# A change to a kernel

A Trainium2 kernel in raw Bass. Each change is traced through the code before it is run; then its result is given, and at the end why.

## The inputs

From the reference program:

~~~python
kernel_name = 'mk_conv_preact_d2_conv_nchw64_r2_ae7098'
~~~

The reference program's inputs, by name, type and shape:

~~~text
x: float32 [32, 32, 96, 96]
L0_conv_fc0_w: float32 [6, 32]
L0_conv_fc0_b: float32 [6]
L0_conv_fc1_w: float32 [6, 32]
L0_conv_fc1_b: float32 [6]
L0_conv_w1: float32 [6, 32, 1, 3, 3]
L0_conv_b1: float32 [6, 32]
L0_conv_w2: float32 [6, 32, 1, 3, 3]
L0_conv_b2: float32 [6, 32]
L1_conv_w_in: float32 [170, 32]
L1_conv_dw_k: float32 [170, 1, 3, 3]
L1_conv_fft_filter: float32 [170, 1, 1, 8, 5]
L1_conv_w_out: float32 [32, 85]
~~~

## The kernel

This version passes the check below. Parts that the changes do not touch are left out, as marked.

~~~python
from contextlib import ExitStack
import numpy as np
import concourse.bass as bass
from concourse import mybir
F32 = mybir.dt.float32
I32 = mybir.dt.int32
ALU = mybir.AluOpType
ACT = mybir.ActivationFunctionType
AX = mybir.AxisListType
P = 128
B, C, H, W = 32, 32, 96, 96
E, K = 6, 3
IMG = P // C
G = B // IMG
PX = H * W
WP = W + 2
TAPS = [(dy, dx) for dy in range(3) for dx in range(3)]
NT = len(TAPS)
GN_EPS = 1e-5
NBLK = 3
RO = H // NBLK
RH = RO + 2
RI = RO + 4
Q = 4
J = C // Q
GB = 2
NGRP = B // GB
NSET = B * J
GJ = GB * J
KX = 3 * RI
# ... lines 31 to 33 left out
XF = C * NBLK * WP
NXIN = 2
JH = J // 2
# ... lines 37 to 51 left out
def conv2_pattern():
    a = np.zeros((3, 3, RO, 3, RH))
    for e in range(3):
        for dy in range(3):
            for r in range(RO):
                a[e, dy, r, e, r + dy] = 1
    return a.reshape(9, RO * M1).astype(np.float32)
def constant_rows():
# ... lines 60 to 73 left out
    return np.tile(v.reshape(12, 1, NBLK * WP), (1, C, 1)).reshape(12, XF).astype(np.float32)
def spread_rows():
    s = np.zeros((GJ, 3, K1))
    s[:, 0, :KX] = 1
    s[:, 1, KX:BIAS0] = 1
    s[0, 2, BIAS0:] = 1
    return s.reshape(GJ, 3 * K1).astype(np.float32)
GATE = ["msum", "mean", "d", "dsum", "dd", "dv", "vsum", "veps", "mx",
# ... lines 82 to 87 left out
NG = len(GATE)
NORM = ["msum", "mean", "d", "dd", "dv", "vsum", "veps", "rstd", "nmr"]
NN = len(NORM)
def experts_part(nc, x, fc0_w, fc0_b, fc1_w, fc1_b, w1, b1, w2, b2, x1, norm2):
# ... lines 92 to 98 left out
    tri_c = inl(np.tile(np.tril(np.ones((E, E)), -1).reshape(1, E, E), (GB, 1, 1)), "lower_first")
    slot_c = inl(np.tile(np.arange(E).reshape(1, E), (GB, 1)), "numbers")
    tab2 = nc.dram_tensor("conv2_tables", [E * RH, T2W], F32, kind="Internal")
    xv = x.rearrange("b (f j) (k r) w -> b f r (j k) w", f=Q, k=NBLK)
    x1v = x1.ap().rearrange("g (b f j) (k r w) -> (g b) f r (j k) w", b=IMG, f=Q, k=NBLK, r=RO)
    n2v = norm2.ap().rearrange("g (b f j) t -> (g b) j f t", b=IMG, f=Q)
    with ExitStack() as ctx:
        def sb(name, shape, dt=F32):
            return ctx.enter_context(nc.sbuf_tensor(name, shape, dt))
        def sem(name):
            return ctx.enter_context(nc.semaphore(name))
# ... lines 110 to 152 left out
        ps1 = ctx.enter_context(nc.psum_tensor("ps1", [P, 4, 512], F32))
        ps2 = ctx.enter_context(nc.psum_tensor("ps2", [P, 2, 512], F32))
        pgA = ctx.enter_context(nc.psum_tensor("pgA", [P, 512], F32))
        pgB = ctx.enter_context(nc.psum_tensor("pgB", [P, 512], F32))
# ... lines 157 to 159 left out
        NUN = NU1 + NU2
# ... lines 161 to 167 left out
        s_tw = sem("tables2_stored")
        s_xr = [sem(f"x_image_loaded{i}") for i in range(4)]
        s_st = [sem(f"x1_stored{i}") for i in range(4)]
        s_xi = [sem(f"x_rows_ready{i}") for i in range(NXIN)]
# ... lines 172 to 193 left out
        PEG = ["moments", "logits", "rows", "scale", "bias"]
        pe_at = lambda g, name: g * len(PEG) + PEG.index(name) + 1
        NCONST = 4 + E
        NGC = 6 + GB * (2 * Q + 2)
# ... lines 198 to 204 left out
        def rows_of(n):
            return xin[n % NXIN][:, :].rearrange("p (c k w) -> p c k w", c=C, k=NBLK)
        def copy_table(copy, v):
            src = ps1[:, v % 4, :]
            if v < NU1:
                return copy(t1e[0:K1, :, 2 * v:2 * v + 2].rearrange("p c r -> p r c"),
                            src[0:K1, 0:2 * E * C].rearrange("p (r c) -> p r c", r=2))
            h, r = divmod(v - NU1, NU2 // 2)
            return copy(t2s[h][0:M1, :].rearrange("p (c r) -> p r c", r=RO)[:, 4 * r:4 * r + 4, :],
                        src[0:M1, 0:4 * C * 3].rearrange("p (r c) -> p r c", r=4))
        @block.sync
        def _(sp):
# ... lines 217 to 231 left out
            def load_image(n):
                s = n % 4
                if n >= 4:
                    sp.wait_ge(s_st[s], (n // 4) * 16 * Q)
                    sp.wait_ge(s_b1, (n - 3) * J)
                for f in range(Q):
                    sp.dma_start(xres[s][RO * f:RO * f + RO, :, :].rearrange("p j (k w) -> p (j k) w", k=NBLK),
                                 xv[n, f]).then_inc(s_xr[s], 16)
            def store_image(n):
                s = n % 4
                sp.wait_ge(s_ev, (n + 1) * J)
                for f in range(Q):
                    sp.dma_start(x1v[n, f], xres[s][RO * f:RO * f + RO, :, :].rearrange("p j (k w) -> p (j k) w", k=NBLK)
                                 ).then_inc(s_st[s], 16)
            def load_taps2(n):
                sp.wait_ge(s_gd, gate_at(n // GB, "esi"))
                if n < 2:
                    sp.wait_ge(s_tw, 32)
                else:
                    sp.wait_ge(s_c2, (n - 1) * J)
                for s in range(K):
                    e = sp.value_load(esi[n // GB % 2][n % GB:n % GB + 1, s:s + 1], min_val=0, max_val=E - 1)
                    for a, m in ((0, RO), (RO, 2)):
                        sp.dma_start(t2s[n % 2][RH * s + a:RH * s + a + m, :],
                                     tab2.ap()[bass.ds(e * RH + a, m), :]).then_inc(s_t2[n % 2], 16)
# ... lines 257 to 279 left out
            def store_norm(g):
                sp.wait_ge(s_nd, norm_at(g, "nmr"))
                for b in range(GB):
                    sp.dma_start(n2v[g * GB + b], n2t[g % 2][J * b:J * b + J, :, :]).then_inc(s_n2[g % 2], 16)
# ... lines 284 to 307 left out
        def _(pool):
            MS = nc.gpsimd.memset
            MS(w1x[:, :], 1.0).then_inc(s_set, 1)
            MS(xin[0][:, :], 0.0).then_inc(s_set, 1)
            MS(mhalf[:, :], -0.5)
            MS(ones[:, :], 1.0).then_inc(s_set, 1)
            for i in range(3):
                last = MS(hid[i][:, :, :, :], 0.0)
            last.then_inc(s_set, 1)
            pool.wait_ge(s_tpe, NUN)
            MS(xin[1][:, :], 0.0).then_inc(s_set, 1)
            def power(g):
                pool.wait_ge(s_gd, gate_at(g, "veps"))
                nc.gpsimd.tensor_tensor(rstd, veps, mhalf[:, :], ALU.pow).then_inc(s_gq, 1)
            def istd_(g):
                pool.wait_ge(s_gd, gate_at(g, "var"))
                nc.gpsimd.tensor_tensor(istd, var, mhalf[0:GB, 0:1], ALU.pow).then_inc(s_gq, 1)
            def norm_power(g):
                pool.wait_ge(s_nd, norm_at(g, "veps"))
                nc.gpsimd.tensor_tensor(ns[:, 2, :], ns[:, 6, :], mhalf[:, :], ALU.pow).then_inc(s_nq, 1)
            def taps1(n):
                pool.wait_ge(s_gd, gate_at(n // GB, "esi"))
                if n == 0:
                    pool.wait_ge(s_ta, NU1 // 2 + 1)
                    pool.wait_ge(s_td, NU1 // 2)
                es = [pool.value_load(esi[n // GB % 2][n % GB:n % GB + 1, s:s + 1], min_val=0, max_val=E - 1)
                      for s in range(K)]
                scale = rs[n // GB % 2][0:K1, n % GB, :].rearrange("p (f j) -> p f j", f=Q)
                for h in range(2):
                    if n > 0:
                        pool.wait_ge(s_c1, ((n - 1) * J + (h + 1) * JH) * 2)
                    for s in range(K):
                        nc.gpsimd.tensor_tensor(
                            t1s[h][0:K1, :, :, s, :],
                            t1e[0:K1, bass.ds(es[s] * C, C), :].rearrange("p (f j) r -> p f j r", f=Q)[:, :, h * JH:(h + 1) * JH, :],
                            scale[:, :, h * JH:(h + 1) * JH].unsqueeze(3).broadcast_to([K1, Q, JH, RH]),
                            ALU.mult).then_inc(s_t1, 1)
            power(0)
            istd_(0)
            taps1(0)
            for g in range(NGRP):
                if g > 0:
                    norm_power(g - 1)
                if g + 1 < NGRP:
                    power(g + 1)
                taps1(2 * g + 1)
                if g + 1 < NGRP:
                    istd_(g + 1)
                    taps1(2 * g + 2)
            norm_power(NGRP - 1)
        @block.scalar
        def _(act):
            A = nc.scalar.activation
            def gate_noise(g):
                act.wait_ge(s_gd, gate_at(g, "nabs"))
                A(ex[:, 0:E], na[:, 0:E], ACT.Exp).then_inc(s_ga, 1)
                act.wait_ge(s_ga, 3 * g + 1)
                A(ln[:, 0:E], ex[:, 0:E], ACT.Ln, bias=1.0).then_inc(s_ga, 1)
            def gate_softmax(g):
                act.wait_ge(s_gd, gate_at(g, "nmax"))
                A(cexp, gsel, ACT.Exp, bias=nmax).then_inc(s_ga, 1)
            def relu(T, h):
                p, n = 2 * T + h, T // J
                if T % J == 0 and h == 0:
                    act.wait_ge(s_gd, gate_at(n // GB, "sc"))
                if h == 0 and T >= 3:
                    act.wait_ge(s_c2, T - 2)
                act.wait_ge(s_c1, p + 1)
                A(hid[T % 3][0:M1, 2 * h:2 * h + 2, :, 1:1 + W],
                  ps1[0:M1, 2 * h:2 * h + 2, 0:NBLK * W].rearrange("p c (k w) -> p c k w", k=NBLK),
                  ACT.Relu, scale=sc[n // GB % 2][0:M1, n % GB:n % GB + 1]).then_inc(s_rl, 1)
            gdma = lambda o, i: act.dma_start(o, i).then_inc(s_gc, 16)
            with nc.allow_non_contiguous_dma(reason="small gate tables, once"):
                gdma(ident[:, :], eye_c.ap())
                gdma(spread[:, :, :], spread_c.ap().rearrange("p (t m) -> p t m", t=3))
                gdma(msk[:, :], mask_c.ap())
                gdma(tri[:, :, :], tri_c.ap())
                gdma(num[:, :], slot_c.ap())
                gdma(b2s[:, :], b2)
                for b in range(GB):
                    o = slice(J * b, J * b + J)
                    for f in range(Q):
                        gdma(fcx[o, f, 0:E], fc1_w[:, J * f:J * f + J].rearrange("e j -> j e"))
                        gdma(fcx[o, f, E:2 * E], fc0_w[:, J * f:J * f + J].rearrange("e j -> j e"))
                    gdma(fcb[b:b + 1, 0:E], fc1_b.rearrange("(a e) -> a e", a=1))
                    gdma(fcb[b:b + 1, E:2 * E], fc0_b.rearrange("(a e) -> a e", a=1))
            for v in range(0, NUN, 2):
                act.wait_ge(s_tpe, v + 1)
                copy_table(nc.scalar.copy, v).then_inc(s_ta, 1)
            gate_noise(0)
            gate_softmax(0)
            act.wait_ge(s_set, NSET0)
            relu(0, 0)
            relu(0, 1)
            for T in range(NSET):
                g, u = T // GJ, T % GJ
                if T + 1 < NSET:
                    relu(T + 1, 0)
                    relu(T + 1, 1)
                if g + 1 < NGRP and u == 7:
                    gate_noise(g + 1)
                if g + 1 < NGRP and u == 9:
                    gate_softmax(g + 1)
        @block.tensor
        def _(pe):
            MM = nc.tensor.matmul
            def moments(g):
                pe.wait_ge(s_ax, (g + 1) * GJ)
                pe.wait_ge(s_mx, (g + 1) * GB)
                if g > 0:
                    pe.wait_ge(s_gd, gate_at(g - 1, "mx"))
                nc.tensor.transpose(pgA[0:GJ, 0:P], smx[:, :, 0], ident[:, :])
                nc.tensor.transpose(pgA[0:GJ, P:2 * P], smx[:, :, 1], ident[:, :])
                nc.tensor.transpose(pgA[0:GJ, 2 * P:3 * P], mxx[:, :], ident[:, :]).then_inc(s_gp, 1)
            def logits(g):
                pe.wait_ge(s_gd, gate_at(g, "pm"))
                if g >= 2:
                    pe.wait_ge(s_nd, norm_at(g - 2, "dv"))
                for f in range(Q):
                    last = MM(pgB[0:GB, 0:2 * E], pm[:, f, :], fcx[:, f, :], start=(f == 0), stop=(f == Q - 1))
                last.then_inc(s_gp, 1)
            def row_scales(g):
                pe.wait_ge(s_gd, gate_at(g, "dg2"))
                o = pgB[0:K1, 32:32 + GB * C]
                MM(o, spread[:, 0, :], dg[:, 0].rearrange("p a f -> p (a f)"), start=True, stop=False)
                MM(o, spread[:, 1, :], dg[:, 1].rearrange("p a f -> p (a f)"), start=False, stop=False)
                MM(o, spread[:, 2, :], ones[:, :], start=False, stop=True).then_inc(s_gp, 1)
            def scales(g):
                pe.wait_ge(s_gd, gate_at(g, "cofx"))
                MM(pgB[0:M1, 16:16 + GB], cofx[:, :, :].rearrange("p s r -> p (s r)"), ident[0:GB, 0:GB], start=True, stop=True)
                MM(pgB[0:E, 20:20 + GB], cofe[:, :], ident[0:GB, 0:GB], start=True, stop=True).then_inc(s_gp, 1)
            def biases(g):
                pe.wait_ge(s_gd, gate_at(g, "cofeT"))
                for j in range(J):
                    last = MM(pgB[:, 96 + GB * j:96 + GB * j + GB], b2x[:, j].rearrange("p f r -> p (f r)"), cofT[:, :],
                              start=True, stop=True)
                last.then_inc(s_gp, 1)
            def norm_moments(g):
                pe.wait_ge(s_a1, (g + 1) * GJ)
                pe.wait_ge(s_gd, gate_at(min(g + 1, NGRP - 1), "cb"))
                if g == NGRP - 1:
                    pe.wait_ge(s_nd, norm_at(g - 1, "dv"))
                nc.tensor.transpose(pgB[0:GJ, 128:256], sm1[g % 2][:, :, 0], ident[:, :])
                nc.tensor.transpose(pgB[0:GJ, 256:384], sm1[g % 2][:, :, 1], ident[:, :]).then_inc(s_np, 1)
# ... lines 452 to 507 left out
            for T in range(NSET):
# ... lines 509 to 511 left out
                if g + 1 < NGRP:
# ... lines 513 to 519 left out
                    if u == 11:
                        biases(g + 1)
                if g > 0 and u == 3:
                    norm_moments(g - 1)
                conv2(T)
            norm_moments(NGRP - 1)
        @block.vector
        def _(dve):
            TS, TT, STT = nc.vector.tensor_scalar, nc.vector.tensor_tensor, nc.vector.scalar_tensor_tensor
            RED, TC = nc.vector.tensor_reduce, nc.vector.tensor_copy
            by_row = lambda t: t.rearrange("p (f r) -> p f r", f=Q)
            spread_q = lambda t: t.unsqueeze(2).broadcast_to([GJ, Q, RO])
            def x_stats(n, a, e):
                dve.wait_ge(s_xr[n % 4], (n // 4 + 1) * 16 * Q)
                if n >= GB and a == 0 and n % GB == 0:
                    dve.wait_ge(s_gp, pe_at(n // GB - 1, "moments"))
                o = n % GB * J
                for j in range(a, e):
                    nc.vector.bn_stats(bnx[:, o + j, :], xres[n % 4][:, j, :]).then_inc(s_bx, 1)
                for j in range(a, e):
                    dve.wait_ge(s_bx, n * J + j + 1)
                    nc.vector.bn_aggr(smx[:, o + j, :], bnx[:, o + j, :]).then_inc(s_ax, 1)
                if e == J:
                    RED(mxx[:, o:o + J], xres[n % 4][:, :, :], axis=AX.X, op=ALU.max).then_inc(s_mx, 1)
            def step(g, name, ins):
                if gate_at(g, name) > 1:
                    dve.wait_ge(s_gd, gate_at(g, name) - 1)
                ins().then_inc(s_gd, 1)
# ... lines 548 to 575 left out
            def gate_logits(g):
                dve.wait_ge(s_gp, pe_at(g, "rows"))
                step(g, "z", lambda: TT(z, pgB[0:GB, 0:2 * E], fcb[:, :], ALU.add))
                step(g, "g", lambda: STT(gate, z0, 0.2, z0, ALU.mult, ALU.max))
                step(g, "nabs", lambda: STT(minus, z6, -1.0, z6, ALU.mult, ALU.min))
                if g >= 2:
                    dve.wait_ge(s_t1, GB * 2 * K * (g - 1))
                step(g, "rs", lambda: TC(rs[g % 2][0:K1, :, :].rearrange("p b (f j) -> p b j f", f=Q),
                                         pgB[0:K1, 32:32 + GB * C].rearrange("p (b j f) -> p b j f", b=GB, f=Q)))
            def gate_noise(g):
                dve.wait_ge(s_ga, 3 * g + 2)
                step(g, "noise", lambda: STT(noise, z6, 0.0, ln[:, 0:E], ALU.max, ALU.add))
                step(g, "nsum", lambda: RED(nsum, noise, axis=AX.X, op=ALU.add))
                step(g, "nmean", lambda: TS(nmean, nsum, -1.0 / E, None, ALU.mult))
                step(g, "dev", lambda: TS(dev, noise, nmean, None, ALU.add))
                step(g, "sq", lambda: TT(sq, dev, dev, ALU.mult))
                step(g, "ss", lambda: RED(ss, sq, axis=AX.X, op=ALU.add))
                step(g, "var", lambda: TS(var, ss, 1.0 / (E - 1), None, ALU.mult))
# ... lines 594 to 609 left out
            def gate_coef(g):
                dve.wait_ge(s_ga, 3 * g + 3)
                step(g, "csum", lambda: RED(csum, cexp, axis=AX.X, op=ALU.add))
                step(g, "crec", lambda: nc.vector.reciprocal(crec, csum))
                step(g, "cof", lambda: TS(cof, cexp, crec, None, ALU.mult))
                step(g, "hc", lambda: TT(hw[:, 1], hot[:, :, :], cof.unsqueeze(2).broadcast_to([GB, K, E]), ALU.mult))
                step(g, "cofe", lambda: RED(cofe[:, :], hw[:, 1].rearrange("p s e -> p e s"), axis=AX.X, op=ALU.add))
                step(g, "he", lambda: TT(hw[:, 2], hot[:, :, :], num[:, :].unsqueeze(1).broadcast_to([GB, K, E]), ALU.mult))
                step(g, "es", lambda: RED(esf[:, :], hw[:, 2], axis=AX.X, op=ALU.add))
                step(g, "esi", lambda: TC(esi[g % 2][:, :], esf[:, :]))
                step(g, "cofx", lambda: TC(cofx[:, :, :], cof.unsqueeze(2).broadcast_to([GB, K, RH])))
            def gate_scales(g):
                dve.wait_ge(s_gp, pe_at(g, "scale"))
                step(g, "sc", lambda: TC(sc[g % 2][0:M1, :], pgB[0:M1, 16:16 + GB]))
                step(g, "cofeT", lambda: TC(cofT[:, :], pgB[0:E, 20:20 + GB]))
            def gate_bias(g):
                dve.wait_ge(s_gp, pe_at(g, "bias"))
                step(g, "cb", lambda: TC(cb[g % 2][:, :, :].rearrange("p j b -> p (j b)"), pgB[:, 96:96 + GB * J]))
            def nstep(g, name, ins):
                if norm_at(g, name) > 1:
                    dve.wait_ge(s_nd, norm_at(g, name) - 1)
                ins().then_inc(s_nd, 1)
            def norm_moments(g):
                dve.wait_ge(s_np, g + 1)
                m_r, v_r = (pgB[0:GJ, (1 + i) * P:(2 + i) * P] for i in range(2))
                d, dd = nd[:, 0, :], nd[:, 1, :]
                nstep(g, "msum", lambda: RED(ns[:, 0, :], by_row(m_r), axis=AX.X, op=ALU.add))
                nstep(g, "mean", lambda: TS(ns[:, 1, :], ns[:, 0, :], 1.0 / RO, None, ALU.mult))
                nstep(g, "d", lambda: TT(by_row(d), by_row(m_r), spread_q(ns[:, 1, :]), ALU.subtract))
                nstep(g, "dd", lambda: TT(dd, d, d, ALU.mult))
                nstep(g, "dv", lambda: TT(dd, v_r, dd, ALU.add))
                nstep(g, "vsum", lambda: RED(ns[:, 5, :], by_row(dd), axis=AX.X, op=ALU.add))
                nstep(g, "veps", lambda: TS(ns[:, 6, :], ns[:, 5, :], 1.0 / RO, GN_EPS, ALU.mult, ALU.add))
            def norm_rows(g):
                dve.wait_ge(s_nq, g + 1)
                if g >= 2:
                    dve.wait_ge(s_n2[g % 2], g // 2 * 16 * GB)
                nstep(g, "rstd", lambda: TC(n2t[g % 2][:, :, 0], ns[:, 2, :]))
                nstep(g, "nmr", lambda: STT(n2t[g % 2][:, :, 1], ns[:, 1, :], -1.0, ns[:, 2, :], ALU.mult, ALU.mult))
            def x1_bn(T):
                n = T // J
                dve.wait_ge(s_ev, T + 1)
                if T >= 2:
                    dve.wait_ge(s_a1, T - 1)
                nc.vector.bn_stats(bn1[:, T % 2, :], xres[n % 4][:, T % J, :]).then_inc(s_b1, 1)
            def x1_aggr(T):
                g = T // GJ
                dve.wait_ge(s_b1, T + 1)
                if g >= 2 and T % GJ == 0:
                    dve.wait_ge(s_np, g - 1)
                nc.vector.bn_aggr(sm1[g % 2][:, T % GJ, :], bn1[:, T % 2, :]).then_inc(s_a1, 1)
            for v in range(1, NUN, 2):
                dve.wait_ge(s_tpe, v + 1)
                copy_table(TC, v).then_inc(s_td, 1)
            dve.wait_ge(s_gc, 16 * NGC)
            dve.wait_ge(s_set, NSET0)
            TC(b2x[:, :, :, :].rearrange("p j f r -> p f j r"),
               b2s[:, :].rearrange("p (f j) -> p f j", f=Q).unsqueeze(3).broadcast_to([E, Q, J, RO]))
            for n in range(GB):
                x_stats(n, 0, J)
            gate_moments(0)
            gate_pool(0)
            gate_logits(0)
            gate_noise(0)
            gate_choose(0)
            gate_coef(0)
            gate_scales(0)
            gate_bias(0)
            for T in range(NSET):
                n, g, u = T // J, T // GJ, T % GJ
                if u == 0:
                    dve.wait_ge(s_gd, gate_at(g, "cb"))
                dve.wait_ge(s_c2, T + 1)
                STT(xres[n % 4][:, T % J, :], ps2[:, T % 2, 0:NBLK * W], cb[g % 2][:, T % J, n % GB:n % GB + 1],
                    xres[n % 4][:, T % J, :], ALU.add, ALU.add).then_inc(s_ev, 1)
                if g + 1 < NGRP:
                    if u < 4:
                        x_stats(2 * g + 2 + u // 2, u % 2 * 4, u % 2 * 4 + 4)
                    if u == 4:
                        gate_moments(g + 1)
                    if u == 5:
                        gate_pool(g + 1)
                    if u == 6:
                        gate_logits(g + 1)
                    if u == 7:
                        gate_noise(g + 1)
                    if u == 8:
                        gate_choose(g + 1)
                    if u == 9:
                        gate_coef(g + 1)
                    if u == 10:
                        gate_scales(g + 1)
                    if u == 11:
                        gate_bias(g + 1)
                if T >= 1:
                    x1_bn(T - 1)
                if T >= 2:
                    x1_aggr(T - 2)
                if g > 0 and u == 3:
                    norm_moments(g - 1)
                if g > 0 and u == 4:
                    norm_rows(g - 1)
            x1_bn(NSET - 1)
            x1_aggr(NSET - 2)
            x1_aggr(NSET - 1)
            norm_moments(NGRP - 1)
            norm_rows(NGRP - 1)
HID = 85
H2 = 2 * HID
T8 = 8
SR = T8
NS = H // SR
NPAIR = W // (2 * T8)
SPX = SR * W
NF = T8 // 2 + 1
NPR = W // T8
NPC = (H // T8) * NPR
NQUAD = 4
NPQ = NPC // NQUAD
PXQ = PX // NQUAD
NV = T8 * T8
NT4 = 44
NCH = 2 * NT4
NCOL = 2 * NCH
NTAPC = NV + 4 * T8 + 4
NPAIRC = NTAPC // 2
SETS = [3, 3, 3, 3, 3, 3, 2, 2]
NSETS = len(SETS)
CUT = [sum(SETS[:s]) for s in range(NSETS + 1)]
SLOTS = max(SETS)
PADR = NPR + 1
PATCHPAD = PADR * PADR
RUN = 4 * SLOTS * PATCHPAD
EDGE = PADR + 1
WSTEP = 4
NW = NPQ // WSTEP
SIDE_SHIFT = [-PADR, PADR, -1, 1]
CORNER_SHIFT = [-PADR - 1, PADR - 1, -PADR + 1, PADR + 1]
def channels_at(h, odd):
    out_half = h ^ odd
    first = NT4 * out_half + odd
    return first, len(range(first, min(NT4 * out_half + NT4, HID), 2))
def cas_table():
    m = np.arange(T8)
    turn = (m[:, None, None, None] * m[None, None, :, None] + m[None, :, None, None] * m[None, None, None, :]) % T8
    a = 2 * np.pi * turn / T8
    return (np.cos(a) + np.sin(a)).reshape(T8, T8, T8 * T8)
def tap_columns():
    cas = cas_table()
    a = np.zeros((NT, NTAPC, T8 * T8))
    def put(q, tap, r, c):
        if 0 <= r < T8 and 0 <= c < T8:
            a[tap, q] = cas[:, :, r * T8 + c].reshape(-1) / (T8 * T8)
    for k, (dy, dx) in enumerate(TAPS):
        for r in range(T8):
            for c in range(T8):
                put(r * T8 + c, k, r + dy - 1, c + dx - 1)
        for m in range(T8):
            q = NV + m
            if dy == 0:
                put(q, k, T8 - 1, m + dx - 1)
            if dy == 2:
                put(q + T8, k, 0, m + dx - 1)
            if dx == 0:
                put(q + 2 * T8, k, m + dy - 1, T8 - 1)
            if dx == 2:
                put(q + 3 * T8, k, m + dy - 1, 0)
        q = NV + 4 * T8
        if (dy, dx) == (0, 0):
            put(q, k, T8 - 1, T8 - 1)
        if (dy, dx) == (2, 0):
            put(q + 1, k, 0, T8 - 1)
        if (dy, dx) == (0, 2):
            put(q + 2, k, T8 - 1, 0)
        if (dy, dx) == (2, 2):
            put(q + 3, k, 0, 0)
    return a.reshape(NT, NTAPC * T8 * T8).astype(np.float32)
def cas_twice():
    c = cas_table().reshape(T8 * T8, T8 * T8).T
    return np.tile(c, (2, 2)).astype(np.float32)
def filter_spread():
    s = np.zeros((T8, NF, T8, T8))
    for u in range(T8):
        for v in range(T8):
            m = (-u) % T8
            if v in (0, T8 // 2):
                s[u, v, u, v] += 0.5
                s[m, v, u, v] += 0.5
            elif v < NF:
                s[u, v, u, v] = 1
            else:
                s[m, T8 - v, u, v] = 1
    return np.tile(s.reshape(T8 * NF, T8 * T8), (1, 2)).astype(np.float32)
def border_select():
    s = np.zeros((T8, T8, T8, T8))
    for m in range(T8):
        s[m, 0, 0, m] = 1
        s[m, 1, T8 - 1, m] = 1
        s[m, 2, m, 0] = 1
        s[m, 3, m, T8 - 1] = 1
    for j, (r, c) in enumerate(((0, 0), (T8 - 1, 0), (0, T8 - 1), (T8 - 1, T8 - 1))):
        s[j, 4, r, c] = 1
    return np.tile(s.reshape(NV, NV), (2, 1)).astype(np.float32)
def filter_part(nc, x1, norm2, w_in, dw_k, filt, w_out, out):
    inl = lambda a, name: nc.inline_tensor(np.ascontiguousarray(a, dtype=np.float32), name=name)
    taps_c = inl(tap_columns(), "tap_columns")
    cas_c = inl(cas_twice(), "hartley")
    spread_c = inl(filter_spread(), "filter_spread")
    select_c = inl(border_select(), "border_select")
    eye_c = inl(np.tile(np.eye(NV), (2, 1)), "eye2")
    x1v = x1.ap().rearrange("g (b c) (q t) -> (g b) q c t", b=IMG, q=NQUAD)
    n2v = norm2.ap().rearrange("g (b c) t -> c (g b) t", b=IMG)
    ov = out.rearrange("n c (q h) w -> n q c (h w)", q=NQUAD)
    with ExitStack() as ctx:
        def sb(name, shape):
            return ctx.enter_context(nc.sbuf_tensor(name, shape, F32))
        def sem(name):
            return ctx.enter_context(nc.semaphore(name))
        tbl = sb("channel_tables", [P, NCH, 2 * NV])
        U = sb("hidden_patches", [P, NCH, NPC])
        gt = sb("gated", [P, NT4, NPC])
        be = [sb(f"border{i}", [P, RUN + 2 * EDGE]) for i in range(2)]
        bd = [sb(f"neighbours{i}", [P, RUN]) for i in range(2)]
        ct = [sb(f"channels_first{i}", [P, 2 * 512]) for i in range(2)]
        gl = [sb(f"gelu{i}", [P, SLOTS * NPC]) for i in range(2)]
        xr = [sb(f"x1_image{i}", [P, PXQ]) for i in range(2)]
        xn = sb("x1_normed", [P, PXQ])
        ident = sb("ident2", [P, NV])
        sel = sb("select", [P, NV])
        wi = sb("w_in_t", [P, NCOL])
        wo = sb("w_out_t", [P, 2, C])
        nrm = sb("norm_scale_bias", [P, B, 2])
        ps = ctx.enter_context(nc.psum_tensor("ps", [P, 8, 512], F32))
        NA = NPAIRC - 1
        ta = [gt[0:NT].rearrange("p a b -> p (a b)")[:, 0:NA * P], gl[0][0:NT, 0:P]]
        mid = U.rearrange("p a b -> p (a b)")[:, 0:NPAIRC * NCOL].rearrange("p (j c) -> p j c", c=NCOL)
        cas_s, fh, w_nat = xn[:, 0:P], xn[:, P:P + NCOL], xn[:, 512:512 + H2]
        k_nat, kT = xn[0:NT, 768:768 + H2], xn[0:NT, 1024:1024 + NCOL]
        fT, spr = xn[0:T8 * NF, 1280:1280 + H2], xn[0:T8 * NF, 1536:1536 + P]
        s_c = sem("tables_loaded")
        s_nw = sem("norm_loaded")
        s_ow = sem("w_out_loaded")
        s_z = sem("zeroed")
        s_k = sem("weights_sorted")
        s_f = sem("filter_spread")
        s_fe = sem("filter_copied")
        s_a = sem("taps_done")
        s_ae = sem("taps_filtered")
        s_x = sem("pixels_done")
        s_xe = [sem(f"pixels_copied{i}") for i in range(2)]
        s_xr = [sem(f"x1_loaded{i}") for i in range(2)]
        s_os = [sem(f"out_stored{i}") for i in range(2)]
        s_xn = sem("x1_normed")
        s_w = sem("w_in_done")
        s_we = [sem(f"w_in_copied{i}") for i in range(2)]
        s_p = sem("border_done")
        s_pe = [sem(f"border_copied{i}") for i in range(2)]
        s_b = [sem(f"neighbours_moved{i}") for i in range(2)]
        s_h = sem("hidden_own_done")
        s_y = sem("hidden_done")
        s_g = sem("gelu_done")
        s_m = sem("gated_done")
        s_t = sem("transposed")
        s_te = [sem(f"transposed_copied{i}") for i in range(2)]
        s_wo = sem("w_out_done")
        s_r = sem("residual_added")
        block = ctx.enter_context(nc.Block())
        NMOVE = 4 + 4
        NG = NPAIRC // 2
        GX = ([(slice(2 * j, 2 * (j + min(5, 32 - j)) - 1, 2), j, min(5, 32 - j)) for j in range(0, 32, 5)]
              + [(slice(NV + a, NV + a + 49, 16), 32 + 4 * a, 4) for a in range(4)] + [(slice(NV + 4, NV + 21, 16), 48, 2)])
        NGX = len(GX)
        def need(eng, s, value):
            if value > 0:
                eng.wait_ge(s, value)
        def half(h):
            return slice(NV * h, NV * h + NV)
        def table_columns(e, h):
            cols, _j, _n = GX[e]
            step = h if cols.step == 2 else 8 * h
            return tbl[:, :, cols.start + step:cols.stop + step:cols.step].rearrange("p c q -> p q c")
        def sorted_channels(copy, to, frm):
            for h in range(2):
                for odd in range(2):
                    first, n = channels_at(h, odd)
                    o = to[:, NCH * h:NCH * h + NCH].rearrange("p (y t) -> p y t", y=2)[:, :, odd:odd + 2 * n - 1:2]
                    last = copy(o, frm.rearrange("p (y t) -> p y t", y=2)[:, :, first:first + 2 * n - 1:2])
            return last
        def patches_of(v):
            return v // 3, 4 * (v % 3)
        @block.sync
        def _(sp):
            cdma = lambda o, i: sp.dma_start(o, i).then_inc(s_c, 16)
            def load(n):
                b = n % 2
                need(sp, s_os[b], n // 2 * 16 * NQUAD)
                for q in range(NQUAD):
                    sp.dma_start(xr[b][C * q:C * q + C, :], x1v[n, q]).then_inc(s_xr[b], 16)
            def store(n):
                b = n % 2
                sp.wait_ge(s_r, (n + 1) * NW)
                for q in range(NQUAD):
                    sp.dma_start(ov[n, q], xr[b][C * q:C * q + C, :]).then_inc(s_os[b], 16)
            def move(S):
                b = S % 2
                sp.wait_ge(s_pe[0], S + 1)
                sp.wait_ge(s_pe[1], S + 1)
                need(sp, s_y, 2 * (S - 1))
                for a in range(4):
                    f = EDGE + SIDE_SHIFT[a]
                    sp.dma_start(bd[b][a:P:8, :], be[b][a:P:8, f:f + RUN]).then_inc(s_b[b], 16)
                for j in range(4):
                    f, r = EDGE + CORNER_SHIFT[j], 8 * j + 4
                    sp.dma_start(bd[b][r:P:NV, :], be[b][r:P:NV, f:f + RUN]).then_inc(s_b[b], 16)
            with nc.allow_non_contiguous_dma(reason="small weight tables, once"):
                cdma(fT, filt.rearrange("o a b u v -> (a b u v) o"))
                cdma(spr, spread_c.ap())
                cdma(k_nat, dw_k.rearrange("o a u v -> (a u v) o"))
                cdma(ta[0], taps_c.ap()[:, 0:NA * P])
                cdma(ta[1], taps_c.ap()[:, NA * P:NPAIRC * P])
                cdma(cas_s, cas_c.ap())
                for q in range(NQUAD):
                    cdma(w_nat[C * q:C * q + C, :], w_in.rearrange("o c -> c o"))
                load(0)
                for q in range(NQUAD):
                    sp.dma_start(nrm[C * q:C * q + C, :, :], n2v).then_inc(s_nw, 16)
                sp.wait_ge(s_z, 1)
                for odd in range(2):
                    for x in range(2):
                        out_half = x ^ odd
                        g = NT4 * out_half
                        n = min(NT4, HID - g)
                        sp.dma_start(wo[NV * x:NV * x + n, odd, :], w_out.rearrange("c o -> o c")[g:g + n, :]).then_inc(s_ow, 16)
            sp.dma_start(sel[:, :], select_c.ap()).then_inc(s_ow, 16)
            sp.dma_start(ident[:, :], eye_c.ap()).then_inc(s_ow, 16)
            load(1)
            for k in range(B):
                for s in range(NSETS):
                    move(NSETS * k + s)
                    if s == 1 and k > 0:
                        store(k - 1)
                    if s == 4 and k > 0 and k + 1 < B:
                        load(k + 1)
            store(B - 1)
            for b in range(2):
                sp.wait_ge(s_os[b], B // 2 * 16 * NQUAD)
        @block.gpsimd
        def _(pool):
            MS = nc.gpsimd.memset
            MS(kT, 0.0)
            MS(wi[:, :], 0.0)
            MS(ct[0][:, :], 0.0)
            MS(ct[1][:, :], 0.0)
            MS(wo[:, :, :], 0.0).then_inc(s_z, 1)
            pool.wait_ge(s_z, 1)
            pool.wait_ge(s_c, 16 * 10)
            sorted_channels(nc.gpsimd.tensor_copy, kT, k_nat)
            sorted_channels(nc.gpsimd.tensor_copy, wi, w_nat).then_inc(s_k, 1)
            for i in range(2):
                MS(be[i][:, :], 0.0)
                MS(bd[i][:, :], 0.0)
            MS(tbl[:, :, NV:2 * NV], 0.0).then_inc(s_z, 1)
            pool.wait_ge(s_nw, 16 * NQUAD)
            pool.wait_ge(s_x, 2 * NGX)
            for k in range(B):
                pool.wait_ge(s_xr[k % 2], (k // 2 + 1) * 16 * NQUAD)
                need(pool, s_w, 2 * NW * k)
                o = xn.rearrange("p (k c r w) -> p k c r w", k=3, r=T8, c=NPR)
                i = xr[k % 2].rearrange("p (k r c w) -> p k c r w", k=3, r=T8, c=NPR)
                for r in range(3):
                    last = nc.gpsimd.tensor_scalar(o[:, r], i[:, r], nrm[:, k, 0:1], nrm[:, k, 1:2], ALU.mult, ALU.add)
                last.then_inc(s_xn, 1)
        def w_in_copy(eng, copy, pair, k, v):
            eng.wait_ge(s_w, 2 * (NW * k + v) + pair + 1)
            o = U.rearrange("p c (q n) -> p q n c", q=NQUAD)[:, 2 * pair:2 * pair + 2, WSTEP * v:WSTEP * v + WSTEP, :]
            i = ps[:, 4 + 2 * pair:6 + 2 * pair, 0:WSTEP * NCH].rearrange("p q (n c) -> p q n c", c=NCH)
            copy(o, i).then_inc(s_we[pair], 1)
        def border_copy(eng, copy, part, S):
            b, n = S % 2, SETS[S % NSETS]
            eng.wait_ge(s_p, S + 1)
            need(eng, s_b[b], S // 2 * NMOVE * 16)
            for i in (2 * part, 2 * part + 1):
                o = be[b][:, EDGE:EDGE + RUN].rearrange("p (i u r c) -> p i u r c", i=4, u=SLOTS, r=PADR)
                last = copy(o[:, i, 0:n, 0:NPR, 0:NPR], ps[:, 4 + i, 0:n * NPC].rearrange("p (u r c) -> p u r c", u=n, r=NPR))
            last.then_inc(s_pe[part], 1)
        def transposed_copy(eng, copy, x, k, v):
            j, r = NW * k + v, slice(NV * x, NV * x + NT4)
            eng.wait_ge(s_t, j + 1)
            need(eng, s_wo, j - 1)
            copy(ct[j % 2][r, :], ps[r, 0:2, :].rearrange("p a b -> p (a b)")).then_inc(s_te[x], 1)
        @block.scalar
        def _(act):
            A = nc.scalar.activation
            act.wait_ge(s_z, 2)
            for e in range(NGX):
                act.wait_ge(s_x, 2 * e + 1)
                n = GX[e][2]
                nc.scalar.copy(table_columns(e, 0), ps[:, 2 * (e % 2), 0:n * NCH].rearrange("p (q c) -> p q c", c=NCH)).then_inc(s_xe[0], 1)
            def gelu(S, odd):
                n = SETS[S % NSETS] * NPC
                act.wait_ge(s_y, 2 * S + odd + 1)
                need(act, s_m, 2 * S + odd - 1)
                A(gl[odd][:, 0:n], ps[:, 2 * odd, 0:n], ACT.Gelu).then_inc(s_g, 1)
            for k in range(B + 1):
                for v in range(NW):
                    if k < B:
                        w_in_copy(act, nc.scalar.copy, 0, k, v)
                    if k > 0:
                        transposed_copy(act, nc.scalar.copy, 0, k - 1, v)
                if k < B:
                    border_copy(act, nc.scalar.copy, 0, NSETS * k)
                    border_copy(act, nc.scalar.copy, 0, NSETS * k + 1)
                    for s in range(NSETS):
                        if s + 2 < NSETS:
                            border_copy(act, nc.scalar.copy, 0, NSETS * k + s + 2)
                        gelu(NSETS * k + s, 0)
                        gelu(NSETS * k + s, 1)
        @block.tensor
        def _(pe):
            MM = nc.tensor.matmul
            pe.wait_ge(s_c, 16 * 10)
            MM(ps[:, 0, 0:H2], spr, fT, start=True, stop=True).then_inc(s_f, 1)
            pe.wait_ge(s_k, 1)
            for g in range(NG):
                need(pe, s_ae, g - 3)
                for j in range(2 * g, 2 * g + 2):
                    h, r = divmod(j, NA)
                    o = (j - 2 * g) * NCOL
                    last = MM(ps[:, 4 + g % 4, o:o + NCOL], ta[h][:, r * P:(r + 1) * P], kT, start=True, stop=True)
                last.then_inc(s_a, 1)
            pe.wait_ge(s_ae, NG)
            for e in range(NGX):
                _cols, j, n = GX[e]
                for h in range(2):
                    need(pe, s_xe[h], e - 1)
                    for g in range(2):
                        last = MM(ps[half(g), 2 * (e % 2) + h, 0:n * NCH], cas_s[half(h), half(g)],
                                  mid[half(h), j:j + n, NCH * g:NCH * g + NCH], start=True, stop=True)
                    last.then_inc(s_x, 1)
            def w_in_step(k, v, pair):
                if v == 0 and pair == 0:
                    pe.wait_ge(s_xn, k + 1)
                need(pe, s_we[pair], NW * k + v)
                if k == 0 and v == 0:
                    pe.wait_ge(s_xe[pair], NGX)
                for i in range(WSTEP):
                    for q in (2 * pair, 2 * pair + 1):
                        cq = slice(C * q, C * q + C)
                        for h in range(2):
                            last = MM(ps[half(h), 4 + q, i * NCH:(i + 1) * NCH], xn[cq, (WSTEP * v + i) * NV:(WSTEP * v + i + 1) * NV], wi[cq, NCH * h:NCH * h + NCH],
                                      start=True, stop=True)
                last.then_inc(s_w, 1)
            def border(S):
                k, s = divmod(S, NSETS)
                need(pe, s_pe[0], S)
                need(pe, s_pe[1], S)
                if s == 0:
                    pe.wait_ge(s_we[0], NW * (k + 1))
                    pe.wait_ge(s_we[1], NW * (k + 1))
                for odd in range(2):
                    for m in range(CUT[s], CUT[s + 1]):
                        o = (m - CUT[s]) * NPC
                        for y in range(2):
                            i, j = 2 * odd + y, NT4 * y + 2 * m + odd
                            for h in range(2):
                                last = MM(ps[half(h ^ y), 4 + i, o:o + NPC], tbl[half(h), j, NV:2 * NV], U[half(h), j, :],
                                          start=True, stop=True)
                last.then_inc(s_p, 1)
            def hidden(S):
                k, s = divmod(S, NSETS)
                need(pe, s_m, 2 * S)
                if s == 0:
                    need(pe, s_r, NW * k)
                for m in range(CUT[s], CUT[s + 1]):
                    o = (m - CUT[s]) * NPC
                    for y in range(2):
                        for odd in range(2):
                            i, j = 2 * odd + y, NT4 * y + 2 * m + odd
                            for h in range(2):
                                first = m == CUT[s]
                                last = MM(ps[half(h ^ odd), i, o:o + NPC], tbl[half(h), j, 0:NV], U[half(h), j, :],
                                          start=first, stop=True, skip_group_check=not first)
                last.then_inc(s_h, 1)
            def add_neighbours(S):
                b, n = S % 2, SETS[S % NSETS]
                pe.wait_ge(s_h, S + 1)
                pe.wait_ge(s_b[b], (S // 2 + 1) * NMOVE * 16)
                v = bd[b].rearrange("p (i u r c) -> p i u r c", i=4, u=SLOTS, r=PADR)
                for odd in range(2):
                    for y in range(2):
                        i = 2 * odd + y
                        for h in range(2):
                            last = MM(ps[half(h ^ odd), i, 0:n * NPC], sel[half(h ^ y), :], v[half(h ^ y), i, 0:n, 0:NPR, 0:NPR],
                                      start=False, stop=True, skip_group_check=True)
                    last.then_inc(s_y, 1)
            def transposes(k, v):
                j = NW * k + v
                if v == 0:
                    pe.wait_ge(s_m, 2 * NSETS * (k + 1))
                need(pe, s_te[0], j)
                need(pe, s_te[1], j)
                for q in range(NQUAD):
                    for i in range(2):
                        for odd in range(2):
                            n = NPQ * q + WSTEP * v + 2 * i + odd
                            o = P * q + NV * i
                            for x in range(2):
                                r = half(x ^ odd)
                                last = MM(ps[NV * x:NV * x + NT4, odd, o:o + NV], gt[r, :, n], ident[r, :], start=True, stop=True)
                last.then_inc(s_t, 1)
            def w_out_step(k, v):
                j = NW * k + v
                pe.wait_ge(s_te[0], j + 1)
                pe.wait_ge(s_te[1], j + 1)
                need(pe, s_r, j - 1)
                for odd in range(2):
                    for q in range(NQUAD):
                        o = ps[C * q:C * q + C, 2 + j % 2, 0:WSTEP * NV].rearrange("p (i s n) -> p s i n", i=2, s=2)[:, odd]
                        last = MM(o, wo[:, odd, :], ct[j % 2][:, 512 * odd + P * q:512 * odd + P * q + P], start=True, stop=True)
                last.then_inc(s_wo, 1)
            pe.wait_ge(s_ow, 16 * 6)
            for k in range(B + 1):
                for v in range(NW):
                    if k < B:
                        w_in_step(k, v, 0)
                        w_in_step(k, v, 1)
                    if k > 0:
                        transposes(k - 1, v)
                        if v > 0:
                            w_out_step(k - 1, v - 1)
                if k > 0:
                    w_out_step(k - 1, NW - 1)
                if k < B:
                    border(NSETS * k)
                    border(NSETS * k + 1)
                    for s in range(NSETS):
                        if s + 2 < NSETS:
                            border(NSETS * k + s + 2)
                        hidden(NSETS * k + s)
                        add_neighbours(NSETS * k + s)
        @block.vector
        def _(dve):
            TT, TC = nc.vector.tensor_tensor, nc.vector.tensor_copy
            nc.vector.memset(fh, 0.0).then_inc(s_fe, 1)
            dve.wait_ge(s_fe, 1)
            dve.wait_ge(s_f, 1)
            sorted_channels(TC, fh, ps[:, 0, 0:H2]).then_inc(s_fe, 1)
            dve.wait_ge(s_fe, 2)
            for g in range(NG):
                dve.wait_ge(s_a, g + 1)
                TT(mid[:, 2 * g:2 * g + 2, :], ps[:, 4 + g % 4, 0:2 * NCOL].rearrange("p (j c) -> p j c", c=NCOL),
                   fh.unsqueeze(1).broadcast_to([P, 2, NCOL]), ALU.mult).then_inc(s_ae, 1)
            dve.wait_ge(s_z, 2)
            for e in range(NGX):
                dve.wait_ge(s_x, 2 * e + 2)
                n = GX[e][2]
                TC(table_columns(e, 1), ps[:, 2 * (e % 2) + 1, 0:n * NCH].rearrange("p (q c) -> p q c", c=NCH)).then_inc(s_xe[1], 1)
            def gate(S, odd):
                k, s = divmod(S, NSETS)
                n = SETS[s]
                dve.wait_ge(s_g, 2 * S + odd + 1)
                if s == 0:
                    need(dve, s_t, NW * k)
                o = gt.rearrange("p (t s) n -> p t s n", s=2)[:, CUT[s]:CUT[s + 1], odd, :]
                TT(o, gl[odd][:, 0:n * NPC].rearrange("p (t m) -> p t m", m=NPC),
                   ps[:, 2 * odd + 1, 0:n * NPC].rearrange("p (t m) -> p t m", m=NPC), ALU.mult).then_inc(s_m, 1)
            def residual(k, v):
                j = NW * k + v
                if v == 0:
                    dve.wait_ge(s_xr[k % 2], (k // 2 + 1) * 16 * NQUAD)
                dve.wait_ge(s_wo, j + 1)
                r, c = patches_of(v)
                t = xr[k % 2].rearrange("p (k r c w) -> p k r c w", k=3, r=T8, c=NPR)[:, r, :, c:c + WSTEP, :]
                TT(t, ps[:, 2 + j % 2, 0:WSTEP * NV].rearrange("p (c r w) -> p r c w", c=WSTEP, r=T8), t, ALU.add).then_inc(s_r, 1)
            for k in range(B + 1):
                for v in range(NW):
                    if k < B:
                        w_in_copy(dve, TC, 1, k, v)
                    if k > 0:
                        transposed_copy(dve, TC, 1, k - 1, v)
                        if v > 0:
                            residual(k - 1, v - 1)
                if k > 0:
                    residual(k - 1, NW - 1)
                if k < B:
                    border_copy(dve, TC, 1, NSETS * k)
                    border_copy(dve, TC, 1, NSETS * k + 1)
                    for s in range(NSETS):
                        if s + 2 < NSETS:
                            border_copy(dve, TC, 1, NSETS * k + s + 2)
                        gate(NSETS * k + s, 0)
                        gate(NSETS * k + s, 1)
_INS = ["x", "L0_conv_fc0_w", "L0_conv_fc0_b", "L0_conv_fc1_w", "L0_conv_fc1_b", "L0_conv_w1", "L0_conv_b1",
        "L0_conv_w2", "L0_conv_b2", "L1_conv_w_in", "L1_conv_dw_k", "L1_conv_fft_filter", "L1_conv_w_out"]
def build(nc, x, fc0_w, fc0_b, fc1_w, fc1_b, w1, b1, w2, b2, w_in, dw_k, filt, w_out, out):
    x1 = nc.dram_tensor("x1", [G, P, PX], F32, kind="Internal")
    norm2 = nc.dram_tensor("norm2", [G, P, 2], F32, kind="Internal")
    experts_part(nc, x, fc0_w, fc0_b, fc1_w, fc1_b, w1, b1, w2, b2, x1, norm2)
    filter_part(nc, x1, norm2, w_in, dw_k, filt, w_out, out)
def kernel(**inputs):
    import numpy as _np
    import concourse.bacc as _bacc
    from concourse import mybir as _mybir
    from concourse.bass_utils import run_bass_kernel_spmd as _run
    nc = _bacc.Bacc("TRN2", target_bir_lowering=False, num_devices=1)
    arrays, args = {}, []
    for name in _INS:
        a = _np.ascontiguousarray(inputs[name])
        arrays[f"in_{name}_dram"] = a
        args.append(nc.dram_tensor(f"in_{name}_dram", a.shape, _mybir.dt.from_np(a.dtype), kind="ExternalInput").ap())
    out = nc.dram_tensor("out_0_dram", (B, C, H, W), F32, kind="ExternalOutput").ap()
    build(nc, *args, out)
    r = _run(nc, [arrays], core_ids=[0])
    return r.results[0]["out_0_dram"]
~~~

## The check

Each version is built for the chip and then run in the instruction-level simulator with its race detector on. The run must end, and the outputs must be finite and agree with the reference within bounds. A version can fail by a data race, a semaphore race, a deadlock, NaN or inf, wrong values, a read of memory that it has not written, or a refusal by the build. The simulator fills memory that was never written with NaN and refuses most reads of bytes that still belong to an earlier tile.

## Change 1, to the kernel above

~~~diff
--- before.py
+++ after.py
@@ -875,6 +875,7 @@
         s_r = sem("residual_added")
         block = ctx.enter_context(nc.Block())
         NMOVE = 4 + 4
+        THIRD = PXQ // 3
         NG = NPAIRC // 2
         GX = ([(slice(2 * j, 2 * (j + min(5, 32 - j)) - 1, 2), j, min(5, 32 - j)) for j in range(0, 32, 5)]
               + [(slice(NV + a, NV + a + 49, 16), 32 + 4 * a, 4) for a in range(4)] + [(slice(NV + 4, NV + 21, 16), 48, 2)])
@@ -900,16 +901,18 @@
         @block.sync
         def _(sp):
             cdma = lambda o, i: sp.dma_start(o, i).then_inc(s_c, 16)
-            def load(n):
+            def load(n, r):
                 b = n % 2
-                need(sp, s_os[b], n // 2 * 16 * NQUAD)
+                need(sp, s_os[b], (3 * (n // 2 - 1) + r + 1) * 16 * NQUAD)
                 for q in range(NQUAD):
-                    sp.dma_start(xr[b][C * q:C * q + C, :], x1v[n, q]).then_inc(s_xr[b], 16)
-            def store(n):
+                    sp.dma_start(xr[b][C * q:C * q + C, THIRD * r:THIRD * (r + 1)],
+                                 x1v[n, q, :, THIRD * r:THIRD * (r + 1)]).then_inc(s_xr[b], 16)
+            def store(n, r):
                 b = n % 2
-                sp.wait_ge(s_r, (n + 1) * NW)
+                sp.wait_ge(s_r, n * NW + 3 * r + 3)
                 for q in range(NQUAD):
-                    sp.dma_start(ov[n, q], xr[b][C * q:C * q + C, :]).then_inc(s_os[b], 16)
+                    sp.dma_start(ov[n, q, :, THIRD * r:THIRD * (r + 1)],
+                                 xr[b][C * q:C * q + C, THIRD * r:THIRD * (r + 1)]).then_inc(s_os[b], 16)
             def move(S):
                 b = S % 2
                 sp.wait_ge(s_pe[0], S + 1)
@@ -930,7 +933,8 @@
                 cdma(cas_s, cas_c.ap())
                 for q in range(NQUAD):
                     cdma(w_nat[C * q:C * q + C, :], w_in.rearrange("o c -> c o"))
-                load(0)
+                for r in range(3):
+                    load(0, r)
                 for q in range(NQUAD):
                     sp.dma_start(nrm[C * q:C * q + C, :, :], n2v).then_inc(s_nw, 16)
                 sp.wait_ge(s_z, 1)
@@ -942,17 +946,25 @@
                         sp.dma_start(wo[NV * x:NV * x + n, odd, :], w_out.rearrange("c o -> o c")[g:g + n, :]).then_inc(s_ow, 16)
             sp.dma_start(sel[:, :], select_c.ap()).then_inc(s_ow, 16)
             sp.dma_start(ident[:, :], eye_c.ap()).then_inc(s_ow, 16)
-            load(1)
+            for r in range(3):
+                load(1, r)
             for k in range(B):
+                if k > 0:
+                    store(k - 1, 0)
+                    store(k - 1, 1)
+                    if k + 1 < B:
+                        load(k + 1, 0)
+                        load(k + 1, 1)
                 for s in range(NSETS):
                     move(NSETS * k + s)
                     if s == 1 and k > 0:
-                        store(k - 1)
-                    if s == 4 and k > 0 and k + 1 < B:
-                        load(k + 1)
-            store(B - 1)
+                        store(k - 1, 2)
+                    if s == 3 and k > 0 and k + 1 < B:
+                        load(k + 1, 2)
+            for r in range(3):
+                store(B - 1, r)
             for b in range(2):
-                sp.wait_ge(s_os[b], B // 2 * 16 * NQUAD)
+                sp.wait_ge(s_os[b], 3 * (B // 2) * 16 * NQUAD)
         @block.gpsimd
         def _(pool):
             MS = nc.gpsimd.memset
@@ -972,7 +984,7 @@
             pool.wait_ge(s_nw, 16 * NQUAD)
             pool.wait_ge(s_x, 2 * NGX)
             for k in range(B):
-                pool.wait_ge(s_xr[k % 2], (k // 2 + 1) * 16 * NQUAD)
+                pool.wait_ge(s_xr[k % 2], 3 * (k // 2 + 1) * 16 * NQUAD)
                 need(pool, s_w, 2 * NW * k)
                 o = xn.rearrange("p (k c r w) -> p k c r w", k=3, r=T8, c=NPR)
                 i = xr[k % 2].rearrange("p (k r c w) -> p k c r w", k=3, r=T8, c=NPR)
@@ -1176,7 +1188,7 @@
             def residual(k, v):
                 j = NW * k + v
                 if v == 0:
-                    dve.wait_ge(s_xr[k % 2], (k // 2 + 1) * 16 * NQUAD)
+                    dve.wait_ge(s_xr[k % 2], 3 * (k // 2 + 1) * 16 * NQUAD)
                 dve.wait_ge(s_wo, j + 1)
                 r, c = patches_of(v)
                 t = xr[k % 2].rearrange("p (k r c w) -> p k r c w", k=3, r=T8, c=NPR)[:, r, :, c:c + WSTEP, :]
~~~

### Trace

1. The diff, hunk by hunk.
- `THIRD = PXQ // 3` is new: PX = 9216, PXQ = 2304, THIRD = 768.
- `load(n, r)` and `store(n, r)` move one third of each `xr[b]` row. The `s_os` need becomes `(3 * (n // 2 - 1) + r + 1) * 64`, and the `s_r` wait becomes `n * NW + 3 * r + 3`.
- The prologue issues three calls each for images 0 and 1.
- The sync loop now issues `store(k-1, 0)`, `store(k-1, 1)`, `load(k+1, 0)`, `load(k+1, 1)` before the moves, `store(k-1, 2)` at s = 1 and `load(k+1, 2)` at s = 3. The tail stores three thirds and waits for `3 * (B // 2) * 64`.
- The Pool and Vector `s_xr` waits are multiplied by 3.

2. Shapes. `x1v[n, q]` is [C, 2304], so `x1v[n, q, :, 768r:768(r+1)]` is [32, 768], and so is `xr[b][C*q:C*q+C, 768r:768(r+1)]`. `ov` is `n q c (h w)` with h·w = 24·96 = 2304, giving the same [32, 768]. The last bound is 2304, inside the tile. Rows are contiguous runs of 3072 bytes. The operands are legal for DMA between DRAM and SBUF.

3. Does a third match what the residual writes? `patches_of(v)` gives `v // 3`, and the view `p (k r c w)` with k = 3, r = 8 makes index k stride 8·96 = 768 elements. Hence v = 0..2 write third 0, v = 3..5 third 1, v = 6..8 third 2. `store(n, r)` waits for n·9 + 3r + 3: for n = 0 that is 3, 6, 9; for n = 15 it is 138, 141, 144; for n = 31 it is 282, 285, 288. Each is exactly the count after the last residual of that third. Later residuals write other columns. The stores read finished data.

4. The load counts. One image adds 3·4·16 = 192 to `s_xr[b]`. Pool and Vector wait for `3 * (k // 2 + 1) * 64`: k = 0 gives 192, k = 2 gives 384, k = 30 gives 3072. Could image k + 2 supply increments early? `load(k+2, 0)` is issued after `store(k, 0)`, which waits for `s_r` from `residual(k, 2)`, and `residual(k, 0)` had waited for all 192 of image k. Every such wait therefore asks for the full total issued so far. Closed by `dve.wait_ge(s_xr[k % 2], 3 * (k // 2 + 1) * 16 * NQUAD)`.

5. Does Pool still read third 0 of image k-1 when image k+1 overwrites it? The Pool read of image k-1 raises `s_xn`, the w_in matmuls of k-1 wait for `pe.wait_ge(s_xn, k + 1)` (with their own k), and the residuals of k-1 come later through gelu, gate and `s_wo`. `store(k-1, 0)` waits for those residuals. The Pool read is over before that load is issued.

6. Do the new waits before the moves close a cycle? At k = 1, sync waits for `s_r` 3 and 6 before `move(8)`. The residuals of image 0 run in the Vector loop at k = 1, v = 1..6, before `border_copy(dve, TC, 1, 8)`, and Tensor issues the matching `w_out_step(0, v-1)` calls before `border(8)`. They need w_in of image 1, loaded in the prologue, and the gated values of image 0, whose moves 0..7 were already issued at k = 0. `load(2, 0)` needs only stores already issued. Nothing needed is behind the waits. `store(k-1, 2)` asks for 9k at s = 1, also reached before the borders of k. No cycle.

7. The `s_os` needs. For n = 0 and 1 the values are -128, -64, 0, so no wait is issued. For n = 2 they are 64, 128, 192. The question is which increments can meet each. At k = 1 the sync queue issues `store(0, 0)`: four DMAs, 64 in all on `s_os[0]`. It then waits for `s_r` ≥ 6 and issues `store(0, 1)`: four more DMAs, another 64 on the same semaphore. Next comes `load(2, 0)` with `s_os[0]` ≥ 64, while up to 128 may be arriving.

8. Does anything make the first 64 belong to `store(0, 0)`? Between the two stores sync waits only for `s_r`, a Vector semaphore that says nothing about store completion. Both stores are issued from SP, but the Trainium skill's page on DMA says completion is not FIFO per issuing engine, that each participating engine posts its own +1, and that two DMAs in flight on one semaphore can meet an intermediate count with the wrong increments. For instance, 48 from three DMAs of `store(0, 0)` plus 16 from one of `store(0, 1)` make 64, with one quarter of third 0 still being read. The elapsed time of the `s_r` wait is no ordering.

9. What follows from meeting it early? `load(2, 0)` writes `xr[0][C*q:C*q+C, 0:768]`, the bytes that `store(0, 0)` reads. The write can land before the read, so a write-after-read on SBUF is unordered too. Its cause is the ambiguous count: the wait at 64 can be met by different sets of increments.

10. The other `s_os` needs. `load(2, 1)` waits for 128, everything issued so far on `s_os[0]`; `store(0, 2)` comes later at s = 1. `load(2, 2)` waits for 192, again the total. At the middle trip k = 15, n = 16, b = 0, `load(16, 0)` needs (3·7 + 1)·64 = 1408; 1344 had been reached by `load(14, 2)`, and `store(14, 0)` plus `store(14, 1)` put another 128 in flight: the same ambiguity. At k = 30 it recurs for n = 31 on `s_os[1]`. At k = 31 there is no load. The tail waits for 3·16·64 = 3072 per buffer, the full total. Only the r = 0 load is faulty, on every k from 1 to 30.

11. Weighing. Shapes, residual counts, load totals and the queue order hold. The fault is in `load(k+1, 0)`: the wait for 64 past the last total is placed after two stores of 64 each on one semaphore. It is present from the first trip with a store, k = 1. The wait itself comes before the overlapping write, so a semaphore race is the expected first report, with the SBUF data race between `store(0, 0)` and `load(2, 0)` as its consequence. A pass would require same-queue DMA completion to count as ordered, which the cited page denies.

Verdict before the run: it fails with a semaphore race (chance of passing: 9 in 100).

### Result

The version failed with a semaphore race.

~~~text
SemaphoreRace: SP (I-18280) waits for semaphore $154 out_stored0 >= 64, which can be met by SP (I-18270) (incremented it to 16), SP (I-18271) (incremented it to 32), SP (I-18272) (incremented it to 48), SP (I-18273) (incremented it to 64) and also by SP (I-18275) (incremented it to 80), SP (I-18276) (incremented it to 96), SP (I-18277) (incremented it to 112), SP (I-18278) (incremented it to 128): on hardware the wait may pass after either.
~~~

## Trying a fix

Steps 7 and 8 found it: the message's 16 to 64 belong to `store(0, 0)` and its 80 to 128 to `store(0, 1)`, while `load(2, 0)` waits for 64. The repair must issue that load before the second store, on every k up to 30.

~~~diff
--- before.py
+++ after.py
@@ -951,9 +951,8 @@
             for k in range(B):
                 if k > 0:
-                    store(k - 1, 0)
-                    store(k - 1, 1)
-                    if k + 1 < B:
-                        load(k + 1, 0)
-                        load(k + 1, 1)
+                    for r in range(2):
+                        store(k - 1, r)
+                        if k + 1 < B:
+                            load(k + 1, r)
                 for s in range(NSETS):
                     move(NSETS * k + s)
~~~

For image 2 the loads now wait at 64, 128 and 192 on `s_os[0]`, each the total issued so far; the next store follows that wait. `load(k + 1, 0)` may write third 0 while residuals 3 to 8 of image k-1 run, but they touch other columns. The added blocking needs only a store already issued, so no cycle appears. The remaining risk is a fault that the first report hid. Chance of passing: 92 in 100.

The patched version passed the check.

The run confirms that the reordered lines pass; the patched version was not run on a chip. It cures the fault. "The repair must issue that load before the second store" is too strong: a semaphore for each third would also serve, with stores and loads left in place. The patch gives up one overlap: `store(k - 1, 1)` is now issued only after `store(k - 1, 0)` has completed, where a load follows.

## Why change 1 failed

A wait on a shared DMA semaphore proves the counted transfers complete only if every increment that it does not count is ordered after the wait or after the counted ones. The check reports a breach of this, and the Trainium skill's DMA page gives the ground. Before the change, one `store` per image fed each count.

Chip harm is unclear. The early pass is real, and nothing orders different DMA engines. But within one engine's queue a later write comes after an earlier read, and the load follows the store with equal shapes. If both split alike, the overwrite may be harmless.

The trace in hindsight. The forecast was right, by the real cause, and steps 7 and 8 decided it. Step 8's conclusion holds, but its example is not a chip case: these 32-partition DMAs each use all 16 engines, and an engine's increment lands only after its earlier writes, so one whole DMA of the second store cannot complete while a DMA of the first is unfinished. The early pass comes from some engines running ahead of others. Step 9's "The write can land before the read" went unproved: it did not test the same-queue read guarantee, and the message names no data race. The data race that step 11 calls a consequence rests on it and is equally unproved. The result confirms that the check does not count the elapsed time of the `s_r` wait as ordering the stores. The recount of step 10 gives 1408 for `load(16, 0)` after 1344, k from 1 to 30, and 3072 at the tail. The patched version keeps the `s_r` thresholds and the `s_xr` totals of steps 3 and 4, so these hold under the check. No step rested on left-out lines.

To carry over. When a transfer is split into parts that share one DMA semaphore, compare each wait value with the total already issued at that point: a value below it identifies no particular part, even on one issuing queue, unless the increments beyond it are ordered after the counted ones. A value equal to it is safe if any later increment is ordered after the wait or after the counted ones.
